# A change to a kernel

A Trainium2 kernel in raw Bass. Each change is traced through the code before it is run; then its result is given, and at the end why.

## The kernel

This version passes the check below. Parts that the changes do not touch are left out, as marked.

~~~python
import math
from contextlib import ExitStack
import concourse.bass as bass
from concourse import mybir
F32 = mybir.dt.float32
F32R = mybir.dt.float32r
U32 = mybir.dt.uint32
I32 = mybir.dt.int32
ALU = mybir.AluOpType
ACT = mybir.ActivationFunctionType
AX = mybir.AxisListType
P = 128
EPS = 1e-5
BIG = 3.0e38
MASKED = -1.0e30
TOP = 2
RSQRT_BITS = float(0x5F3759DF)
def build(nc, x, ctx_in, fside, wqkv, head_affine, rope, wo1, bo, wq2, wk2, wv2, wo2, gate_w, gate_up_w, down_w, out):
    B, S, D = x.shape
    H = 16
    HD = D // H
    E2 = wq2.shape[1]
    HD2 = E2 // H
    T = S // P
    KD = D // P
    SLOT = 32
    GH = P // SLOT
# ... lines 28 to 31 left out
    F = F2 // 2
    FT = F // P
    NT = B * T
# ... lines 35 to 40 left out
    TILES = (B * S * TOP + NE * (P - 1)) // P
    TILES += TILES % 2
    SPARE_TILES = TILES - B * S * TOP // P
    REGION = B * S + P
    SPARE = NE * REGION
    ROWS = SPARE + SPARE_TILES * P
    xs_dram = nc.dram_tensor("xs_dram", [ROWS, D], F32, kind="Internal").ap()
    ys_dram = nc.dram_tensor("ys_dram", [TILES * P, D], F32, kind="Internal").ap()
    with ExitStack() as ctx:
        def sb(name, shape, dt=F32):
            return ctx.enter_context(nc.sbuf_tensor(name, shape, dt))
        bank = ctx.enter_context(nc.psum_tensor("bank", [P, 8, 512], F32))
# ... lines 53 to 60 left out
        with ExitStack() as att:
            def sa(name, shape, dt=F32):
                return att.enter_context(nc.sbuf_tensor(name, shape, dt))
# ... lines 64 to 84 left out
            with nc.sbuf_tensor("qkv", [P, T, 3 * D], F32) as qkv:
# ... lines 86 to 121 left out
            scattered = att.enter_context(nc.semaphore("scattered"))
            with nc.semaphore("loaded") as loaded, nc.semaphore("pool_set") as pool_set, \
                    nc.semaphore("tab") as tab, \
                    nc.sbuf_tensor("btmp", [P, T, 2 * GH, HD], F32) as btmp, nc.Block() as block:
                LOADS = 12
# ... lines 127 to 174 left out
                def _(dve):
                    dve.wait_ge(loaded, 16 * LOADS)
                    HH = HD // 2
# ... lines 178 to 212 left out
            def ln_pool(pool, steps, root):
                pool.wait_ge(steps, 2 * T + 1)
                nc.gpsimd.tensor_tensor(rstd[:], rstd[:], half_neg[:, 0:T], ALU.pow).then_inc(root, 1)
            QKV_PARTS = ((0, 2 * D), (2 * D, 3 * D))
            def f32(ap):
                return ap.bitcast(F32)
            with ExitStack() as stage:
                def sem(name):
                    return stage.enter_context(nc.semaphore(name))
                xn0 = stage.enter_context(nc.sbuf_tensor("xn0", [P, T, D], F32))
                xT0 = stage.enter_context(nc.sbuf_tensor("xT0", [P, KD, S], F32))
# ... lines 224 to 227 left out
                def _(sp):
                    sp.dma_start(xa[:], x_v[0]).then_inc(x_in, 16)
                @block.gpsimd
                def _(pool):
                    ln_pool(pool, steps, root)
                @block.vector
                def _(dve):
                    ln_vector(dve, xa, xn0, lambda t: dve.wait_ge(x_in, 16), lambda: None, steps, root, xn_ready)
                @block.tensor
                def _(pe):
                    for k in range(KD):
                        for t in range(T):
                            if k == 0:
                                pe.wait_ge(xn_ready, t + 1)
                            mm = nc.tensor.transpose(bank[:, k, t * P:(t + 1) * P], xn0[:, t, k * P:(k + 1) * P], ident[:])
                        mm.then_inc(produced, 1)
                    pe.wait_ge(evacuated, KD)
                    for n in range(2 * T):
                        t, (lo, hi) = n // 2, QKV_PARTS[n % 2]
                        if n >= 6:
                            pe.wait_ge(evacuated, KD + n - 5)
                        for k in range(KD):
                            mm = nc.tensor.matmul(bank[:, 2 + n % 6, 0:hi - lo], xT0[:, k, t * P:(t + 1) * P], w_qkv[:, k, lo:hi],
                                                  start=(k == 0), stop=(k == KD - 1))
                        mm.then_inc(produced, 1)
                @block.scalar
                def _(act):
                    for k in range(KD):
                        act.wait_ge(produced, k + 1)
                        nc.scalar.copy(xT0[:, k, :], bank[:, k, :]).then_inc(evacuated, 1)
                    for n in range(2 * T):
                        t, (lo, hi) = n // 2, QKV_PARTS[n % 2]
                        act.wait_ge(produced, KD + n + 1)
                        nc.scalar.copy(qkv[:, t, lo:hi], bank[:, 2 + n % 6, 0:hi - lo]).then_inc(evacuated, 1)
            nc.all_engine_barrier(sems_to_clear=range(x_in.num, evacuated.num + 1))
            LEAD, VALUES_LAG = 4, 9
            U = H * T
            S_BANK, T_BANK, O_BANK, J_BANK = 0, 3, 5, 7
            NPS = 5
            def scatter(n):
                t, j = divmod(n, TOP)
                nc.gpsimd.indirect_dma_start(
                    out=xs_dram, out_offset=bass.IndirectOffsetOnAxis(ap=batch_slot[:, j, t:t + 1], axis=0),
                    in_=xn[:, t, :], in_offset=None).then_inc(scattered, 16)
            class Soft:
                def __init__(self, sem, keys, mask, scale):
                    self.keys, self.mask, self.scale = keys, mask, scale
                    self.scored = sem("scored")
                    self.masked = sem("masked")
                    self.exped = sem("exped")
                    self.inverted = sem("inverted")
                    self.normed = sem("normed")
                    self.turned = sem("turned")
                    self.high = sem("high")
                    self.low = sem("low")
                    self.valued = sem("valued")
                def mask_scores(self, dve, u):
                    dve.wait_ge(self.scored, u + 1)
                    if u >= 3:
                        dve.wait_ge(self.exped, u - 2)
                    n = self.keys(u)
                    nc.vector.tensor_tensor_reduce(s_sb[:, u % 3, 0:n], bank[:, S_BANK + u % 3, 0:n], self.mask(u), -self.scale,
                                                   BIG, ALU.add, ALU.min, negmax[:, u:u + 1]).then_inc(self.masked, 1)
                def exp(self, act, u):
                    act.wait_ge(self.masked, u + 1)
                    if u >= NPS:
                        act.wait_ge(self.turned, u - NPS + 1)
                    n = self.keys(u)
                    nc.scalar.activation(p_sb[:, u % NPS, 0:n], s_sb[:, u % 3, 0:n], ACT.Exp, bias=negmax[:, u:u + 1],
                                         scale=-1.0, accum_out=psum_row[:, u:u + 1]).then_inc(self.exped, 1)
                def invert(self, dve, u):
                    dve.wait_ge(self.exped, u + 1)
                    nc.vector.reciprocal(pinv[:, u:u + 1], psum_row[:, u:u + 1]).then_inc(self.inverted, 1)
                def norm(self, pool, u):
                    pool.wait_ge(self.inverted, u + 1)
                    n = self.keys(u)
                    nc.gpsimd.tensor_scalar(p_sb[:, u % NPS, 0:n], p_sb[:, u % NPS, 0:n], pinv[:, u:u + 1], 1.0,
                                            ALU.mult, ALU.mult).then_inc(self.normed, 1)
                def turn(self, pe, u):
                    pe.wait_ge(self.normed, u + 1)
                    if u >= 2:
                        pe.wait_ge(self.low, u - 1)
                    for kt in range(self.keys(u) // P):
                        mm = nc.tensor.transpose(bank[:, T_BANK + u % 2, kt * P:(kt + 1) * P],
                                                 p_sb[:, u % NPS, kt * P:(kt + 1) * P], ident[:])
                    mm.then_inc(self.turned, 1)
                def halves(self, u, dst):
                    h, t = divmod(u, T)
                    n = self.keys(u) // P
                    return (dst[:, h % 2, 0:n, t * P:(t + 1) * P],
                            bank[:, T_BANK + u % 2, 0:n * P].rearrange("p (k q) -> p k q", k=n))
                def move_high(self, act, u):
                    act.wait_ge(self.turned, u + 1)
                    if u >= 2 * T:
                        act.wait_ge(self.valued, (u // T - 1) * T)
                    dst, src = self.halves(u, pH)
                    nc.scalar.copy(dst, src).then_inc(self.high, 1)
                def move_low(self, dve, u):
                    dve.wait_ge(self.high, u + 1)
                    dst, src = self.halves(u, pL)
                    nc.vector.tensor_tensor(dst, src, f32(self.halves(u, pH)[0]), ALU.subtract).then_inc(self.low, 1)
                def values(self, pe, n, stationary, rows, first_key_only):
                    h, kt = divmod(n, T)
                    if kt == 0:
                        pe.wait_ge(self.low, (h + 1) * T)
                    lo = kt * P if first_key_only else 0
                    for part in (pH, pL):
                        mm = nc.tensor.matmul(bank[0:rows, O_BANK + h % 2, lo:S], stationary(h, kt), part[:, h % 2, kt, lo:S],
                                              start=(kt == 0 and part is pH), stop=(kt == T - 1 and part is pL))
                    mm.then_inc(self.valued, 1)
            def self_attention():
                with ExitStack() as stage:
                    def sem(name):
                        return stage.enter_context(nc.semaphore("s_" + name))
                    def ss(name, shape, dt=F32):
                        return stage.enter_context(nc.sbuf_tensor(name, shape, dt))
                    v_pad = ss("v_pad", [P, T, H, SLOT], F32R)
                    tok = ss("tok", [P, T, 3, GH, SLOT], F32R)
                    qkT = ss("qkT", [P, 2, 3, S], F32R)
                    cen = ss("cen", [P, T, 2 * GH, HD])
                    tmp = ss("tmp", [P, T, 2 * GH, HD])
                    rq = ss("rq", [P, T, 2 * GH, HD])
                    hsum = ss("hsum", [P, T * 2 * GH])
                    hvar = ss("hvar", [P, T * 2 * GH])
                    hstd = ss("hstd", [P, T * 2 * GH])
                    first = c_in = sem("c_in")
                    m_in, v_high, v_low, rope_steps, first_low = sem("m_in"), sem("v_high"), sem("v_low"), sem("rope_steps"), sem("first_low")
                    split_high, split_low, qk_turned, qk_moved = sem("split_high"), sem("split_low"), sem("qk_turned"), sem("qk_moved")
                    soft = Soft(sem, lambda u: (u % T + 1) * P,
                                lambda u: causal[:, S - u % T * P:S - u % T * P + (u % T + 1) * P], SCALE1)
                    biased, stored = sem("biased"), sem("stored")
                    last = stored
                    block = stage.enter_context(nc.Block())
                    UG = GH * T
                    HH = HD // 2
                    NEWTON = [step + str(n) for n in range(3) for step in ("square", "times", "better")]
                    PARTS = ["sum", "center", "squares", "squares_sum", "variance", "shift", "guess", "half", *NEWTON,
                             "scale", "sin0", "sin1", "cos", "add", "beta"]
                    ROPE_UP_TO = {0: "sum", 1: "center", 2: "squares", 4: "guess", 5: "times0", 6: "better1", 7: "better2",
                                  8: "sin1", 9: "add", 10: "beta"}
                    SPLIT_AT, TURN_AT = 11, 13
                    BIAS_AT = 4
                    SCATTER_AT = {g * UG + 4 * n + 2: g * 2 + n for g in range(G1) for n in range(2)}
                    def turn_bank(g, a):
                        return J_BANK if g else O_BANK + a
                    def lower(engine, a):
                        side = slice(HD, 2 * HD) if a < 2 else slice(0, HD)
                        high = slice(0, HD) if a < 2 else slice(HD, 2 * HD)
                        return engine.tensor_tensor(tok[:, :, a, :, side], rq[:, :, min(a, 1) * GH:(min(a, 1) + 1) * GH, :],
                                                    f32(tok[:, :, a, :, high]), ALU.subtract)
                    def group(g):
                        return qkv[:, :, 2 * GH * HD * g:2 * GH * HD * (g + 1)]
                    @block.sync
                    def _(sp):
                        one = bass.ds(b, 1)
                        sp.dma_start(mb[:], m_v[one].rearrange("a p t d -> p (a t) d")).then_inc(m_in, 16)
                        sp.wait_ge(biased, T)
                        sp.dma_start(cb[:], c_v[one].rearrange("a p t d -> p (a t) d")).then_inc(c_in, 16)
                        sp.wait_ge(c_in, 16)
                        sp.wait_ge(m_in, 16)
                    @block.vector
                    def _(dve):
                        def rope(g, part):
                            k = PARTS.index(part)
                            if g or k:
                                dve.wait_ge(rope_steps, len(PARTS) * g + k)
                            x4 = group(g).rearrange("p t (h d) -> p t h d", d=HD)
                            flat = lambda a: a[:].rearrange("p t h d -> p (t h) d")
                            wide = lambda a: a[:, :, None].to_broadcast([P, T * 2 * GH, HD])
                            if part == "sum":
                                ins = nc.vector.tensor_reduce(hsum[:].rearrange("p (t h) -> p t h", t=T), x4, AX.X, ALU.add)
                            elif part == "center":
                                ins = nc.vector.scalar_tensor_tensor(cen[:].rearrange("p t h d -> p t h d"), wide(hsum).rearrange(
                                    "p (t h) d -> p t h d", t=T), -1.0 / HD, x4, ALU.mult, ALU.add)
                            elif part == "squares":
                                ins = nc.vector.tensor_tensor(tmp[:], cen[:], cen[:], ALU.mult)
                            elif part == "squares_sum":
# ... lines 405 to 407 left out
                            elif part == "shift":
                                ins = nc.vector.tensor_scalar(hstd[:].bitcast(I32), hvar[:].bitcast(I32), 1, None, ALU.logical_shift_right)
                            elif part == "guess":
                                ins = nc.vector.tensor_scalar(hstd[:].bitcast(I32), hstd[:].bitcast(I32), -1.0, RSQRT_BITS, ALU.mult, ALU.add)
                            elif part == "half":
                                ins = nc.vector.tensor_scalar(hvar[:], hvar[:], -0.5, None, ALU.mult)
                            elif part.startswith("square"):
                                ins = nc.vector.tensor_tensor(hsum[:], hstd[:], hstd[:], ALU.mult)
                            elif part.startswith("times"):
                                ins = nc.vector.tensor_tensor(hsum[:], hsum[:], hvar[:], ALU.mult)
                            elif part.startswith("better"):
                                ins = nc.vector.scalar_tensor_tensor(hstd[:], hsum[:], 1.5, hstd[:], ALU.add, ALU.mult)
                            elif part == "scale":
                                ins = nc.vector.tensor_tensor(flat(cen), flat(cen), wide(hstd), ALU.mult)
                            elif part in ("sin0", "sin1"):
                                half = int(part[-1])
                                cols = slice(half * HH, (half + 1) * HH)
                                ins = nc.vector.tensor_tensor(flat(tmp)[:, :, cols], flat(cen)[:, :, 1 - half:HD:2],
                                                              flat(gsin)[:, :, cols], ALU.mult)
                            elif part == "cos":
                                ins = nc.vector.tensor_tensor(cen[:], cen[:], gcos[:], ALU.mult)
                            elif part == "add":
                                ins = nc.vector.tensor_tensor(cen[:], cen[:], tmp[:], ALU.add)
                            else:
                                if g >= 2:
                                    dve.wait_ge(split_low, 3 * (g - 1))
                                ins = nc.vector.tensor_tensor(rq[:], cen[:], bsum[:], ALU.add)
                            ins.then_inc(rope_steps, 1)
                        for part in PARTS:
                            rope(0, part)
                        done = 0
                        for a in range(3):
                            dve.wait_ge(split_high, a // 2 + 1)
                            lower(nc.vector, a).then_inc(first_low, 1)
                        for i in range(U + LEAD + 1):
                            if i < U:
                                soft.mask_scores(dve, i)
                            if 1 <= i <= U:
                                soft.invert(dve, i - 1)
                            if LEAD + 1 <= i:
                                soft.move_low(dve, i - LEAD - 1)
                            g, k = divmod(i, UG)
                            if g < G1 - 1:
                                end = PARTS.index(ROPE_UP_TO[k]) + 1 if k in ROPE_UP_TO else done
                                for part in PARTS[done:end]:
                                    rope(g + 1, part)
                                done = end % len(PARTS)
                    @block.gpsimd
                    def _(pool):
                        v = qkv[:, :, 2 * D:3 * D].rearrange("p t (h d) -> p t h d", d=HD)
                        pool.wait_ge(v_high, 1)
                        for t in range(T):
                            nc.gpsimd.tensor_tensor(v_pad[:, t, :, HD:2 * HD], v[:, t], f32(v_pad[:, t, :, 0:HD]),
                                                    ALU.subtract).then_inc(v_low, 1)
                        for i in range(U + 1):
                            if i >= 1:
                                soft.norm(pool, i - 1)
                            if BIAS_AT <= i < BIAS_AT + T:
                                t = i - BIAS_AT
                                nc.gpsimd.tensor_tensor(xb[:, t, :], xa[:, t, :], b_o[:], ALU.add).then_inc(biased, 1)
                            g, k = divmod(i, UG)
                            if g < G1 - 1:
                                a = k - SPLIT_AT
                                if 0 <= a < 3:
                                    pool.wait_ge(split_high, 2 * (g + 1) + a // 2 + 1)
                                    lower(nc.gpsimd, a).then_inc(split_low, 1)
                            if i in SCATTER_AT:
                                scatter(SCATTER_AT[i])
                    @block.scalar
                    def _(act):
                        def split_upper(g):
                            act.wait_ge(rope_steps, len(PARTS) * (g + 1))
                            if g:
                                act.wait_ge(qk_turned, 3 * g)
                            nc.scalar.copy(tok[:, :, 0:2, :, 0:HD].rearrange("p t a h d -> p t (a h) d"), rq[:]).then_inc(split_high, 1)
                            nc.scalar.copy(tok[:, :, 2, :, HD:2 * HD], rq[:, :, GH:2 * GH, :]).then_inc(split_high, 1)
                        def move_qk(g, a):
                            act.wait_ge(qk_turned, 3 * g + a + 1)
                            if g >= 2:
                                act.wait_ge(soft.scored, UG * (g - 1))
                            nc.scalar.copy(qkT[:, g % 2, a, :], bank[:, turn_bank(g, a), :]).then_inc(qk_moved, 1)
                        def store(h):
                            g, i = divmod(h, GH)
                            act.wait_ge(soft.valued, T * (h + 1))
                            nc.scalar.copy(o1T[SLOT * i:SLOT * (i + 1), g, :], bank[0:SLOT, O_BANK + h % 2, :]).then_inc(stored, 1)
                        nc.scalar.copy(v_pad[:, :, :, 0:HD], qkv[:, :, 2 * D:3 * D].rearrange("p t (h d) -> p t h d", d=HD)
                                       ).then_inc(v_high, 1)
                        split_upper(0)
                        for a in range(3):
                            move_qk(0, a)
                        for i in range(U + VALUES_LAG + 1):
                            if i < U:
                                soft.exp(act, i)
                            if LEAD <= i < U + LEAD:
                                soft.move_high(act, i - LEAD)
                            g, k = divmod(i, UG)
                            if g < G1 - 1:
                                if k == SPLIT_AT:
                                    split_upper(g + 1)
                                if TURN_AT <= k < TURN_AT + 3:
                                    move_qk(g + 1, k - TURN_AT)
                            n = i - VALUES_LAG
                            if n >= 1 and n % T == 0:
                                store(n // T - 1)
                    @block.tensor
                    def _(pe):
                        def turn_qk(g, a):
                            if g == 0:
                                pe.wait_ge(first_low, a + 1)
                            else:
                                pe.wait_ge(split_low, 3 * (g - 1) + a + 1)
                                pe.wait_ge(qk_moved, 3 * g + a)
                            for t in range(T):
                                mm = nc.tensor.transpose(bank[:, turn_bank(g, a), t * P:(t + 1) * P],
                                                         f32(tok[:, t, a, :, :].rearrange("p h d -> p (h d)")), ident[:])
                            mm.then_inc(qk_turned, 1)
                        def scores(u):
                            h, t = divmod(u, T)
                            g, i = divmod(h, GH)
                            if u % UG == 0:
                                pe.wait_ge(qk_moved, 3 * (g + 1))
                            if u >= 3:
                                pe.wait_ge(soft.masked, u - 2)
                            part = slice(SLOT * i, SLOT * (i + 1))
                            n = max(soft.keys(u), 2 * P)
                            for k in (1, 2):
                                mm = nc.tensor.matmul(bank[:, S_BANK + u % 3, 0:n], qkT[part, g % 2, 0, t * P:(t + 1) * P],
                                                      qkT[part, g % 2, k, 0:n], start=(k == 1), stop=(k == 2))
                            mm.then_inc(soft.scored, 1)
                        for a in range(3):
                            turn_qk(0, a)
                        for i in range(U + VALUES_LAG):
                            if i < U:
                                scores(i)
                            if LEAD <= i < U + LEAD:
                                soft.turn(pe, i - LEAD)
                            n = i - VALUES_LAG
                            if n >= 0:
                                h = n // T
                                if n == 0:
                                    pe.wait_ge(v_low, T)
                                if n % T == 0 and h >= 2:
                                    pe.wait_ge(stored, h - 1)
                                soft.values(pe, n, lambda h, kt: v_pad[:, kt, h, :], SLOT, True)
                            g, k = divmod(i, UG)
                            if g < G1 - 1 and TURN_AT <= k < TURN_AT + 3:
                                turn_qk(g + 1, k - TURN_AT)
                nc.all_engine_barrier(sems_to_clear=range(first.num, last.num + 1))
            def project_pair(w, src, j, ks=range(KD)):
                for k in ks:
                    mm = nc.tensor.matmul(bank[:, J_BANK, :], w[:, k, j * P:(j + 1) * P], src[:, k, :],
                                          start=(k == 0), stop=(k == KD - 1))
                return mm
            LOWER, UPPER = slice(0, P // 2), slice(P // 2, P)
            def k_high(j, done):
                for i, part in enumerate((LOWER, UPPER)):
                    nc.scalar.copy(kH[part, j % 2, i, :], bank[part, J_BANK, :]).then_inc(done, 1)
            def k_low(j, done):
                for i, part in enumerate((LOWER, UPPER)):
                    nc.vector.tensor_tensor(kL[part, j % 2, :], bank[part, J_BANK, :], f32(kH[part, j % 2, i, :]),
                                            ALU.subtract).then_inc(done, 1)
            def k_twice(sp, j, done):
                for i, (src, dst) in enumerate(((LOWER, UPPER), (UPPER, LOWER))):
                    sp.dma_start(f32(kH[dst, j % 2, i, :]), f32(kH[src, j % 2, i, :])).then_inc(done, 16)
            def middle(v2s):
                with ExitStack() as stage:
                    def sem(name):
                        return stage.enter_context(nc.semaphore("m_" + name))
# ... lines 576 to 581 left out
                    VJ = 2 * T
                    @block.sync
                    def _(sp):
                        sp.wait_ge(k_is_high, 2)
                        k_twice(sp, 0, k_is_twice)
                        sp.wait_ge(k_is_twice, 32)
                    @block.gpsimd
                    def _(pool):
                        ln_pool(pool, steps, root)
# ... lines 591 to 620 left out
                    def v_half(n, side):
                        t, half = divmod(n, 2)
                        heads = H // 2
                        return v2s[:, t, half * heads:(half + 1) * heads, side * HD2:(side + 1) * HD2]
# ... lines 625 to 639 left out
                        def v_lower(n):
                            dve.wait_ge(v_high, n + 1)
                            nc.vector.tensor_tensor(v_half(n, 1), bank[:, 6 + n % 2, :].rearrange("p (h d) -> p h d", d=HD2),
                                                    f32(v_half(n, 0)), ALU.subtract).then_inc(v_low, 1)
# ... lines 644 to 656 left out
            def cross_attention(v2s):
                with ExitStack() as stage:
                    def sem(name):
                        return stage.enter_context(nc.semaphore("c_" + name))
                    def ss(name, shape, dt=F32):
                        return stage.enter_context(nc.sbuf_tensor(name, shape, dt))
# ... lines 663 to 667 left out
                    k_is_twice = [sem("k_twice0"), sem("k_twice1")]
                    soft = Soft(sem, lambda u: S, lambda u: mb[:, u % T, :], 1.0)
                    low_out, stored = sem("low_out"), sem("stored")
                    last = stored
                    block = stage.enter_context(nc.Block())
                    UG = GH2 * T
                    K_AT, Q_AT = 0, UG // 2
                    K_END, Q_END = K_AT + KD - 1, Q_AT + KD - 1
                    @block.sync
                    def _(sp):
                        sp.dma_start(xa[:], x_v[bass.ds(b_next, 1)].rearrange("a p t d -> p (a t) d")).then_inc(x_in, 16)
                        for j in range(1, G2):
                            sp.wait_ge(k_is_high, 2 * j)
                            k_twice(sp, j, k_is_twice[j % 2])
                        sp.wait_ge(x_in, 16)
                    @block.tensor
                    def _(pe):
                        def scores(u):
                            h, t = divmod(u, T)
                            j, i = divmod(h, GH2)
                            if u % UG == 0:
                                pe.wait_ge(q_low, 2 * (j + 1))
                                if j:
                                    pe.wait_ge(k_is_low, 2 * j)
                                    pe.wait_ge(k_is_twice[j % 2], 32 * ((j + 1) // 2))
                            if u >= 3:
                                pe.wait_ge(soft.masked, u - 2)
                            mine = (LOWER, UPPER)[i]
                            dst = bank[:, S_BANK + u % 3, :]
                            q = qS[:, j % 2, i, t * P:(t + 1) * P]
                            nc.tensor.matmul(dst, q, kH[:, j % 2, i, :], start=True, stop=False)
                            nc.tensor.matmul(dst, q[mine], kL[mine, j % 2, :], start=False, stop=True).then_inc(soft.scored, 1)
                        project_pair(w_q2, xT, 0).then_inc(q_made, 1)
                        for i in range(U + VALUES_LAG):
                            if i < U:
                                scores(i)
                            if LEAD <= i < U + LEAD:
                                soft.turn(pe, i - LEAD)
                            j, k = divmod(i, UG)
                            if j < G2 - 1 and K_AT <= k <= K_END:
                                if k == K_AT and j:
                                    pe.wait_ge(q_low, 2 * (j + 1))
                                mm = project_pair(w_k2, cT, j + 1, [k - K_AT])
                                if k == K_END:
                                    mm.then_inc(k_made, 1)
                            if j < G2 - 1 and Q_AT <= k <= Q_END:
                                if k == Q_AT:
                                    pe.wait_ge(k_is_low, 2 * (j + 1))
                                mm = project_pair(w_q2, xT, j + 1, [k - Q_AT])
                                if k == Q_END:
                                    mm.then_inc(q_made, 1)
                            n = i - VALUES_LAG
                            if n >= 0:
                                h = n // T
                                if n % T == 0 and h >= 2:
                                    pe.wait_ge(stored, h - 1)
                                soft.values(pe, n, lambda h, kt: v2s[:, kt, h, :], P, False)
                    @block.scalar
                    def _(act):
                        def q_upper(j):
                            act.wait_ge(q_made, j + 1)
                            if j >= 2:
                                act.wait_ge(soft.scored, UG * (j - 1))
                            for i, part in enumerate((LOWER, UPPER)):
                                nc.scalar.copy(qS[part, j % 2, i, :], bank[part, J_BANK, :]).then_inc(q_high, 1)
                        def k_upper(j):
                            act.wait_ge(k_made, j)
                            if j >= 2:
                                act.wait_ge(soft.scored, UG * (j - 1))
                            k_high(j, k_is_high)
                        def lower_out(h):
                            act.wait_ge(soft.valued, T * (h + 1))
                            if h:
                                act.wait_ge(stored, h)
                            nc.scalar.copy(out_low[:], bank[UPPER, O_BANK + h % 2, :]).then_inc(low_out, 1)
                        q_upper(0)
                        for i in range(U + VALUES_LAG + 1):
                            if i < U:
                                soft.exp(act, i)
                            if LEAD <= i < U + LEAD:
                                soft.move_high(act, i - LEAD)
                            j, k = divmod(i, UG)
                            if j < G2 - 1 and k == K_END:
                                k_upper(j + 1)
                            if j < G2 - 1 and k == Q_END:
                                q_upper(j + 1)
                            n = i - VALUES_LAG
                            if n >= 1 and n % T == 0:
                                lower_out(n // T - 1)
                    @block.vector
                    def _(dve):
                        def q_lower(j):
                            for i, (src, dst) in enumerate(((LOWER, UPPER), (UPPER, LOWER))):
                                dve.wait_ge(q_high, 2 * j + i + 1)
                                nc.vector.tensor_tensor(qS[dst, j % 2, i, :], bank[src, J_BANK, :], f32(qS[src, j % 2, i, :]),
                                                        ALU.subtract).then_inc(q_low, 1)
                        def k_lower(j):
                            dve.wait_ge(k_is_high, 2 * j)
                            k_low(j, k_is_low)
                        def store(h):
                            dve.wait_ge(low_out, h + 1)
                            nc.vector.tensor_tensor(o2T[(LOWER, UPPER)[h % 2], h // 2, :], bank[LOWER, O_BANK + h % 2, :],
                                                    out_low[:], ALU.add).then_inc(stored, 1)
                        q_lower(0)
                        for i in range(U + VALUES_LAG + 2):
                            if i < U:
                                soft.mask_scores(dve, i)
                            if 1 <= i <= U:
                                soft.invert(dve, i - 1)
                            if LEAD + 1 <= i < U + LEAD + 1:
                                soft.move_low(dve, i - LEAD - 1)
                            j, k = divmod(i, UG)
                            if j < G2 - 1 and k == K_END + 1:
                                k_lower(j + 1)
                            if j < G2 - 1 and k == Q_END + 1:
                                q_lower(j + 1)
                            n = i - VALUES_LAG - 1
                            if n >= 1 and n % T == 0:
                                store(n // T - 1)
                    @block.gpsimd
                    def _(pool):
                        for u in range(U):
                            soft.norm(pool, u)
                nc.all_engine_barrier(sems_to_clear=range(first.num, last.num + 1))
            def route():
                with ExitStack() as stage:
                    def sem(name):
                        return stage.enter_context(nc.semaphore("r_" + name))
                    xna = stage.enter_context(nc.sbuf_tensor("xna", [P, T, D], F32))
                    xTa = stage.enter_context(nc.sbuf_tensor("xTa", [P, KD, S], F32))
                    first = projected = sem("projected")
                    added, steps, root, xn_ready = sem("added"), sem("steps"), sem("root"), sem("xn_ready")
                    steps_a, root_a, xna_ready = sem("steps_a"), sem("root_a"), sem("xna_ready")
                    turned, moved, logits, picked, exped = sem("turned"), sem("moved"), sem("logits"), sem("picked"), sem("exped")
                    turned_a, moved_a, qkv_made, qkv_moved = sem("turned_a"), sem("moved_a"), sem("qkv_made"), sem("qkv_moved")
                    chosen_ready, ranked, slotted, saved = sem("chosen"), sem("ranked"), sem("slotted"), sem("saved")
                    last = saved
                    block = stage.enter_context(nc.Block())
                    ROUTER_BANK, RANK_BANK, TOTAL_BANK = 0, 1, 2
                    @block.sync
                    def _(sp):
                        sp.wait_ge(added, T)
                        sp.dma_start(out_b[bass.ds(b, 1)].rearrange("a p t d -> p (a t) d"), xb[:]).then_inc(saved, 16)
                        sp.wait_ge(saved, 16)
                    @block.gpsimd
                    def _(pool):
                        ln_pool(pool, steps_a, root_a)
                        ln_pool(pool, steps, root)
                    @block.tensor
                    def _(pe):
                        def turn(src, ready, done):
                            for k in range(KD):
                                for t in range(T):
                                    if k == 0:
                                        pe.wait_ge(ready, t + 1)
                                    mm = nc.tensor.transpose(bank[:, 4 + k, t * P:(t + 1) * P], src[:, t, k * P:(k + 1) * P], ident[:])
                                mm.then_inc(done, 1)
                        def project(n):
                            t, (lo, hi) = n // 2, QKV_PARTS[n % 2]
                            if n >= 2:
                                pe.wait_ge(qkv_moved, n - 1)
                            for k in range(KD):
                                mm = nc.tensor.matmul(bank[:, 6 + n % 2, 0:hi - lo], xTa[:, k, t * P:(t + 1) * P], w_qkv[:, k, lo:hi],
                                                      start=(k == 0), stop=(k == KD - 1))
                            mm.then_inc(qkv_made, 1)
                        for t in range(T):
# ... lines 834 to 837 left out
                            if t == 1:
                                turn(xna, xna_ready, turned_a)
                        pe.wait_ge(moved_a, KD)
                        for n in range(T):
                            project(n)
                        turn(xn, xn_ready, turned)
                        project(T)
                        pe.wait_ge(moved, KD)
# ... lines 846 to 857 left out
                    def _(act):
                        def move(n):
                            t, (lo, hi) = n // 2, QKV_PARTS[n % 2]
                            act.wait_ge(qkv_made, n + 1)
                            nc.scalar.copy(qkv[:, t, lo:hi], bank[:, 6 + n % 2, 0:hi - lo]).then_inc(qkv_moved, 1)
# ... lines 863 to 873 left out
                        for t in range(T):
                            nc.scalar.activation(ew[:, t, :], top[:, t, 0:TOP], ACT.Exp, bias=ntop[:, t:t + 1], scale=1.0
                                                 ).then_inc(exped, 1)
                        for n in range(T + 2, 2 * T):
# ... lines 878 to 887 left out
                        def step(ins):
                            nonlocal n
                            n += 1
                            ins.then_inc(picked, 1)
                            dve.wait_ge(picked, n)
# ... lines 893 to 927 left out
            with nc.Fori(0, B) as b:
                b_next = (b + 1) % B
                self_attention()
                with ExitStack() as cross:
                    v2s = cross.enter_context(nc.sbuf_tensor("v2s", [P, T, H, 2 * HD2], F32R))
# ... lines 933 to 935 left out
            with nc.semaphore("pad_steps") as pad_steps, nc.semaphore("pad_ready") as pad_ready, \
                    nc.semaphore("padded") as padded, nc.Block() as block:
                @block.vector
                def _(dve):
                    nc.vector.tensor_tensor(pad_f[:], used[:], region[:], ALU.add).then_inc(pad_steps, 1)
                    dve.wait_ge(pad_steps, 1)
                    nc.vector.tensor_scalar(pad_f[:], pad_f[:], lane[:], None, ALU.add).then_inc(pad_steps, 1)
                    dve.wait_ge(pad_steps, 2)
                    nc.vector.tensor_copy(pad_row[:], pad_f[:]).then_inc(pad_ready, 1)
                @block.gpsimd
                def _(pool):
                    for n in range(T * TOP):
                        scatter(n)
                    pool.wait_ge(pad_ready, 1)
                    pool.wait_ge(scattered, 16 * (SPARE_TILES + T * TOP * (B + 1)))
                    for e in range(NE):
                        pool.indirect_dma_start(
                            out=xs_dram, out_offset=bass.IndirectOffsetOnAxis(ap=pad_row[:, e:e + 1], axis=0),
                            in_=zeros[:], in_offset=None).then_inc(padded, 16)
                    pool.wait_ge(padded, 16 * NE)
        with ExitStack() as moe:
            def sm(name, shape, dt=F32):
                return moe.enter_context(nc.sbuf_tensor(name, shape, dt))
# ... lines 959 to 982 left out
            with ExitStack() as sems:
                def sem(name):
                    return sems.enter_context(nc.semaphore(name))
# ... lines 986 to 992 left out
                XT_BANK, GATE_BANK, UP_BANK, HT_BANK, DOWN_BANK = 0, 1, 3, 5, 6
                PAIRS = TILES // 2
# ... lines 995 to 1012 left out
                    def load(i, q):
                        row = pool.value_load(row_of[0:1, bass.ds(i, 1)], min_val=0, max_val=ROWS - P)
                        pool.dma_start(xs[:, q, :], xs_dram[bass.ds(row, P), :]).then_inc(loaded[q], 16)
# ... lines 1016 to 1022 left out
                def _(pe):
                    def turn(i, q):
                        pe.wait_ge(loaded[q], 16 * i)
                        for k in range(KD):
                            mm = nc.tensor.transpose(bank[:, XT_BANK, k * P:(k + 1) * P], xs[:, q, k * P:(k + 1) * P], ident[:])
                        mm.then_inc(turned, 1)
                    def expert(i):
                        return pe.value_load(expert_of[0:1, bass.ds(i, 1)], min_val=0, max_val=NE - 1)
                    def widen(q, e, first_bank, column, done):
                        for k in range(KD):
                            mm = nc.tensor.matmul(bank[:, first_bank + q, :], xsT[:, q, k * P:(k + 1) * P],
                                                  w_gu[:, bass.ds(e * KD + k, 1), column:column + F].rearrange("p a f -> p (a f)"),
                                                  start=(k == 0), stop=(k == KD - 1))
                        mm.then_inc(done, 1)
                    def turn_hidden(i, q):
                        pe.wait_ge(hidden, i + 2)
                        for f in range(FT):
                            mm = nc.tensor.transpose(bank[:, HT_BANK, f * P:(f + 1) * P], hid[:, q, f * P:(f + 1) * P], ident[:])
                        mm.then_inc(h_turned, 1)
                    def down(i, q, e):
                        pe.wait_ge(hidT_ready, i + 1)
                        pe.wait_ge(ys_ready, i + 1)
                        for f in range(FT):
                            mm = nc.tensor.matmul(bank[:, DOWN_BANK + q, 0:D], hidT[:, q, f * P:(f + 1) * P],
                                                  w_dn[:, bass.ds(e * FT + f, 1), :].rearrange("p a d -> p (a d)"),
                                                  start=(f == 0), stop=(f == FT - 1))
                        mm.then_inc(downed, 1)
                    pe.wait_ge(map_ready, 1)
                    turn(1, 0)
                    pe.wait_ge(xsT_ready, 1)
                    pe.wait_ge(w_in, 48)
                    e = expert(0)
                    widen(0, e, GATE_BANK, 0, gated)
                    turn(1, 1)
                    widen(0, e, UP_BANK, F, upped)
                    def tile_step(it, j, last=False):
                        i = 2 * it + j
                        q, r = j, 1 - j
                        e, e_next = expert(i), expert(i + 1)
                        pe.wait_ge(xsT_ready, i + 2)
                        widen(r, e_next, GATE_BANK, 0, gated)
                        turn_hidden(i, q)
                        if not last:
                            turn(it + 2, q)
                        widen(r, e_next, UP_BANK, F, upped)
                        down(i, q, e)
# ... lines 1069 to 1076 left out
                    def move_x(i, q):
                        act.wait_ge(turned, i + 1)
                        nc.scalar.copy(xsT[:, q, :], bank[:, XT_BANK, 0:KD * P]).then_inc(xsT_ready, 1)
                    def silu(i, q):
                        act.wait_ge(gated, i + 1)
                        act.wait_ge(hidden, i)
                        nc.scalar.activation(sil[:, q, :], bank[:, GATE_BANK + q, :], ACT.Silu).then_inc(silued, 1)
                    def move_y(it, j):
                        act.wait_ge(downed, 2 * it + j + 1)
                        act.wait_ge(stored[j], 16 * it + 16)
                        nc.scalar.copy(ys[:, j, :], bank[:, DOWN_BANK + j, 0:D]).then_inc(ys_ready, 1)
# ... lines 1088 to 1101 left out
                def _(dve):
                    n = 0
                    def step(ins):
                        nonlocal n
                        n += 1
                        ins.then_inc(map_steps, 1)
                        dve.wait_ge(map_steps, n)
                    LOG_P = P.bit_length() - 1
# ... lines 1110 to 1131 left out
                    def multiply(i, q):
                        dve.wait_ge(silued, i + 1)
                        dve.wait_ge(upped, i + 1)
                        nc.vector.tensor_tensor(hid[:, q, :], bank[:, UP_BANK + q, :], sil[:, q, :], ALU.mult).then_inc(hidden, 1)
                    def move_hidden(i, q):
                        dve.wait_ge(h_turned, i + 1)
                        nc.vector.tensor_copy(hidT[:, q, :], bank[:, HT_BANK, :]).then_inc(hidT_ready, 1)
# ... lines 1139 to 1155 left out
            RING = 4
            yg = sm("yg", [P, RING, TOP, D])
            with ExitStack() as sems:
                def sem(name):
                    return sems.enter_context(nc.semaphore(name))
# ... lines 1161 to 1164 left out
                def _(pool):
                    for t in range(NT):
                        if t >= RING:
                            pool.wait_ge(combined, TOP * (t - RING + 1))
                        for j in range(TOP):
                            pool.indirect_dma_start(
                                out=yg[:, t % RING, j, :], out_offset=None, in_=ys_dram,
                                in_offset=bass.IndirectOffsetOnAxis(ap=ys_row[:, j, t:t + 1], axis=0)).then_inc(gathered[t % RING], 16)
                @block.vector
                def _(dve):
                    for t in range(NT):
                        dve.wait_ge(gathered[t % RING], 16 * TOP * (t // RING + 1))
                        for j in range(TOP):
                            if j:
                                dve.wait_ge(combined, TOP * t + j)
                            nc.vector.scalar_tensor_tensor(x_all[:, t, :], yg[:, t % RING, j, :], share[:, t, j:j + 1],
                                                           x_all[:, t, :], ALU.mult, ALU.add).then_inc(combined, 1)
                @block.sync
                def _(sp):
                    for b in range(B):
                        sp.wait_ge(combined, TOP * T * (b + 1))
                        sp.dma_start(out_v[:, b * T:(b + 1) * T, :], x_all[:, b * T:(b + 1) * T, :]).then_inc(out_done, 16)
                    sp.wait_ge(out_done, 16 * B)
def kernel(x, ctx_1024, fside_Bx1xSxS2_0, L0_attn_Wq, L0_attn_Wk, L0_attn_Wv, L0_attn_q_gamma, L0_attn_q_beta,
# ... lines 1189 to 1194 left out
    B, S, D = x.shape
    HD = D // 16
    as_np = lambda a: np.ascontiguousarray(np.asarray(a))
    theta = np.arange(S)[:, None] * np.exp(-np.arange(0, HD, 2) / HD * math.log(10000.0))[None, :]
    cos, sin = np.repeat(np.cos(theta), 2, axis=1), np.repeat(np.sin(theta), 2, axis=1)
    sin[:, :HD // 2] *= -1.0
    rope = np.stack([cos, sin]).astype(np.float32)
    wo1 = np.repeat(as_np(L0_attn_Wo).T.reshape(16, 1, HD, D), 2, axis=1)
    wq, wk = (as_np(w).T.reshape(D, 4, D // 4) for w in (L0_attn_Wq, L0_attn_Wk))
# ... lines 1204 to 1214 left out
    args = [nc.dram_tensor(k, a.shape, mybir.dt.from_np(a.dtype), kind="ExternalInput").ap() for k, a in arrays.items()]
    args.append(nc.dram_tensor("out_dram", x.shape, F32, kind="ExternalOutput").ap())
# ... lines 1217 to 1219 left out
~~~

## The check

Each version is built for the chip and then run in the instruction-level simulator with its race detector on. The run must end, and the outputs must be finite and agree with the reference within bounds. A version can fail by a data race, a semaphore race, a deadlock, NaN or inf, wrong values, a read of memory that it has not written, or a refusal by the build. The simulator fills memory that was never written with NaN and refuses most reads of bytes that still belong to an earlier tile.

## Change 1, to the kernel above

~~~diff
--- before.py
+++ after.py
@@ -260,7 +260,7 @@
                         act.wait_ge(produced, KD + n + 1)
                         nc.scalar.copy(qkv[:, t, lo:hi], bank[:, 2 + n % 6, 0:hi - lo]).then_inc(evacuated, 1)
             nc.all_engine_barrier(sems_to_clear=range(x_in.num, evacuated.num + 1))
-            LEAD, VALUES_LAG = 4, 9
+            TURN_LAG, HIGH_LAG, LOW_LAG, VALUES_LAG = 4, 3, 4, 9
             U = H * T
             S_BANK, T_BANK, O_BANK, J_BANK = 0, 3, 5, 7
             NPS = 5
@@ -439,13 +439,13 @@
                         for a in range(3):
                             dve.wait_ge(split_high, a // 2 + 1)
                             lower(nc.vector, a).then_inc(first_low, 1)
-                        for i in range(U + LEAD + 1):
+                        for i in range(U + LOW_LAG):
                             if i < U:
                                 soft.mask_scores(dve, i)
                             if 1 <= i <= U:
                                 soft.invert(dve, i - 1)
-                            if LEAD + 1 <= i:
-                                soft.move_low(dve, i - LEAD - 1)
+                            if i >= LOW_LAG:
+                                soft.move_low(dve, i - LOW_LAG)
                             g, k = divmod(i, UG)
                             if g < G1 - 1:
                                 end = PARTS.index(ROPE_UP_TO[k]) + 1 if k in ROPE_UP_TO else done
@@ -498,8 +498,8 @@
                         for i in range(U + VALUES_LAG + 1):
                             if i < U:
                                 soft.exp(act, i)
-                            if LEAD <= i < U + LEAD:
-                                soft.move_high(act, i - LEAD)
+                            if HIGH_LAG <= i < U + HIGH_LAG:
+                                soft.move_high(act, i - HIGH_LAG)
                             g, k = divmod(i, UG)
                             if g < G1 - 1:
                                 if k == SPLIT_AT:
@@ -539,8 +539,8 @@
                         for i in range(U + VALUES_LAG):
                             if i < U:
                                 scores(i)
-                            if LEAD <= i < U + LEAD:
-                                soft.turn(pe, i - LEAD)
+                            if TURN_LAG <= i < U + TURN_LAG:
+                                soft.turn(pe, i - TURN_LAG)
                             n = i - VALUES_LAG
                             if n >= 0:
                                 h = n // T
@@ -701,8 +701,8 @@
                         for i in range(U + VALUES_LAG):
                             if i < U:
                                 scores(i)
-                            if LEAD <= i < U + LEAD:
-                                soft.turn(pe, i - LEAD)
+                            if TURN_LAG <= i < U + TURN_LAG:
+                                soft.turn(pe, i - TURN_LAG)
                             j, k = divmod(i, UG)
                             if j < G2 - 1 and K_AT <= k <= K_END:
                                 if k == K_AT and j:
@@ -744,8 +744,8 @@
                         for i in range(U + VALUES_LAG + 1):
                             if i < U:
                                 soft.exp(act, i)
-                            if LEAD <= i < U + LEAD:
-                                soft.move_high(act, i - LEAD)
+                            if HIGH_LAG <= i < U + HIGH_LAG:
+                                soft.move_high(act, i - HIGH_LAG)
                             j, k = divmod(i, UG)
                             if j < G2 - 1 and k == K_END:
                                 k_upper(j + 1)
@@ -774,8 +774,8 @@
                                 soft.mask_scores(dve, i)
                             if 1 <= i <= U:
                                 soft.invert(dve, i - 1)
-                            if LEAD + 1 <= i < U + LEAD + 1:
-                                soft.move_low(dve, i - LEAD - 1)
+                            if LOW_LAG <= i < U + LOW_LAG:
+                                soft.move_low(dve, i - LOW_LAG)
                             j, k = divmod(i, UG)
                             if j < G2 - 1 and k == K_END + 1:
                                 k_lower(j + 1)
~~~

### Trace

1. Hunks, in order.
 - Constants: `LEAD, VALUES_LAG = 4, 9` becomes `TURN_LAG, HIGH_LAG, LOW_LAG, VALUES_LAG = 4, 3, 4, 9`. No buffer, bank or semaphore is added.
 - `self_attention`, vector: `move_low` goes from `i - 5` to `i - 4`, and the trip count from U+5 to U+4. It touches `pL`, `pH`, banks 3 and 4, `high`, `low`.
 - `self_attention`, scalar: `move_high` goes from `i - 4` to `i - 3`. It touches `pH`, banks 3 and 4, `turned`, `valued`, `high`.
 - `self_attention`, tensor: `turn` stays at `i - 4` under a new name.
 - `cross_attention`, tensor, scalar, vector: the same three shifts.

2. Sizes. `nc.scalar.copy(xT0[:, k, :], bank[:, k, :])` copies 512 columns into S columns, so S = 512 and T = S // P = 4. GH = 128 // 32 = 4, so `UG = GH * T` = 16 in self-attention. H = 16, so U = 64. The definition of G1 is left out, but sixteen heads in groups of four give four groups. `SCATTER_AT` agrees: 2 * G1 scatters cover T * TOP = 8. So `g < G1 - 1` holds for g = 0.

3. Do the shifts remove an ordering over data? All waits live inside the `Soft` methods and are unchanged: `move_high` still waits `self.turned, u + 1`, and for u >= 8 also `self.valued, (u // T - 1) * T`. `move_low` still waits `self.high, u + 1`, and `turn` still waits `self.low, u - 1`. Bank T_BANK + u % 2 is thus written only after the second reader of unit u-2 has finished. The order of units on each engine is also kept, so no race arises from the shift. What changes is where these waits sit between other work of the same queue.

4. Loop ends. Vector: i runs 0..67, `move_low(i - 4)` covers 0..63. Scalar: `HIGH_LAG <= i < U + HIGH_LAG` covers 0..63 within 74 trips. Tensor: `turn` covers 0..63. Every unit is still handled once.

5. First trips. Scalar at i = 3 issues `exp(3)` and then `move_high(0)`, which needs `turned >= 1`. `turn(0)` is on tensor at i = 4, behind `scores(4)`. That waits `soft.masked, u - 2` = 2, from vector trips 0 and 1. `turn(0)` needs `normed >= 1`, hence `exp(0)` and `invert(0)`, both already behind. So scalar trip i now depends on tensor trip i+1. Can tensor trip i+1 depend on something scalar does after its `move_high` in trip i?

6. Vector trip i, against the same cycle: `move_low(i - 4)` needs `high >= i - 3`, which scalar gives in trip i-1 after tensor trip i's `turn(i - 4)`. Tensor trip i's scores need masks only up to unit i-3, from earlier vector trips. Vector `invert(i - 1)` needs `exp(i - 1)`, which precedes `move_high(i - 4)` on scalar. These steady waits close without a cycle.

7. Scalar trip 11: `move_high(8)` needs `turned >= 9` and `valued >= 4`. Tensor trip 12 supplies both: `scores(12)`, `turn(8)`, `values(3)`. `scores(12)` needs `masked >= 10` and `turn(8)` needs `low >= 7`, so neither needs the rest of scalar trip 11. Then `split_upper(1)` runs, waiting on `rope_steps`, whose "beta" is in vector trip 10. This trip goes through.

8. Scalar trips 13 and 14 carry `move_qk(1, 0)` and `move_qk(1, 1)`, after `move_high(10)` and `move_high(11)`.
 - `turn_qk(1, 0)` is in tensor trip 13, needing `split_low >= 1` from pool trip 11 and `qk_moved >= 3`, which group 0 gave.
 - Tensor trip 14 does `scores(14)`, `turn(10)`, values, then `turn_qk(1, 1)` waiting `qk_moved >= 4`. `turn(10)` comes first, so scalar trip 13 passes `move_high(10)` and does `move_qk(1, 0)`: the count is 4.
 - Tensor trip 15 does `scores(15)`, `turn(11)`, `values(6)`, then `turn_qk(1, 2)` waiting `qk_moved >= 5`. Scalar trip 14 passes on `turn(11)` and raises it to 5.

 After tensor trip 15, `qk_turned` is 6 and `turned` is 12.

9. Scalar trip 15. `exp(15)` needs `masked >= 16` and `turned >= 11`; both are reachable. Next is `soft.move_high(act, i - HIGH_LAG)` = `move_high(12)`, with `act.wait_ge(self.turned, u + 1)`, so `turned >= 13`. Only after that does the code reach `if TURN_AT <= k < TURN_AT + 3: move_qk(g + 1, k - TURN_AT)`, with k = 15, giving `move_qk(1, 2)`, the increment that makes `qk_moved` 6.

10. Tensor trip 16. The thirteenth `turned` comes from `turn(12)`, at i = 12 + TURN_LAG = 16. The trip begins with `scores(16)`: u % UG = 0, g = 1, so `pe.wait_ge(qk_moved, 3 * (g + 1))` waits for 6. The count is 5. `turn(12)` follows this wait in the same tensor block.

11. The cycle: tensor waits at `scores(16)` for `move_qk(1, 2)`; scalar holds `move_qk(1, 2)` behind `move_high(12)`; `move_high(12)` waits for `turn(12)`; `turn(12)` is behind `scores(16)`. Could another instruction raise either count? `turned` is incremented only in `turn`, on tensor; `qk_moved` only in `move_qk`, on scalar. The Trainium skill's architecture page gives each engine its own instruction stream and program counter, joined only by semaphores, so neither stream skips its wait. With the old lag, scalar trip 15 needed only `turn(11)`, from tensor trip 15, and no cycle existed.

12. Cross-attention has its own shifts, and part of its setup is left out; it is reached only after `self_attention` ends, so it cannot fail first.

13. Weighing: no race, illegal operand or out-of-range index came out of the moved calls. The circular wait at unit 16 depends only on program order and fixed counts, so it holds on every schedule, in the first batch. The forecast is a hang with tensor at `qk_moved >= 6` and scalar at `turned >= 13`.

Verdict before the run: it deadlocks (chance of passing: 2 in 100).

### Result

The version deadlocked.

~~~text
DeadlockException: Deadlock detected!
simulate(): machine quiescent with 8 timeline(s) still parked — deadlock:
  Core 0: PE waits for ACT, ACT waits for PE.
  The program has branches, so an instruction said to be still to come may never run.
  Core 0: PE is stuck at I-1751 (EventSemaphore, just before kernel.py:534): s_qk_moved (Sem119) is 5 and must be >= 6. ACT I-1156 (TensorCopy, kernel.py:488) adds 1 on each pass of its loop, and ACT is stuck in that loop at I-1243; 11 more instructions would add to it.
  Core 0: ACT is stuck at I-1243 (EventSemaphore, just before kernel.py:324): s_turned (Sem125) is 12 and must be >= 13. PE I-1631 (Matmult, kernel.py:311) adds 1 on each pass of its loop, and PE is stuck in that loop at I-1751; 63 more instructions would add to it.
  Core 0: SP is stuck at I-2321 (EventSemaphore): barrier_Pool_Activation_PE_DVE_SP_release (Sem97) is 0 and must be >= 1. PL I-2324 (EventSemaphore, just before kernel.py:555) would add 4, but comes 70 instructions after I-1022, where PL is stuck; 11 more instructions would add to it.
  Core 0: DVE is stuck at I-529 (EventSemaphore, just before kernel.py:289): s_scored (Sem120) is 16 and must be >= 17. PE I-1619 (Matmult, kernel.py:534) adds 1 on each pass of its loop, and PE is stuck in that loop at I-1751; 63 more instructions would add to it.
  Core 0: PL is stuck at I-1022 (TensorScalarPtr, kernel.py:304): s_inverted (Sem123) is 15 and must be >= 16. DVE I-390 (Reciprocal, kernel.py:300) a
~~~

## Trying a fix

Steps 9 to 11 found this fault. PE is stuck with `s_qk_moved` at 5, needing 6; ACT with `s_turned` at 12, needing 13. A repair must issue `move_qk(1, 2)` ahead of `move_high(12)` on scalar, which leaves the shortened lag alone.

~~~diff
--- before.py
+++ after.py
@@ -499,6 +499,4 @@
                             if i < U:
                                 soft.exp(act, i)
-                            if HIGH_LAG <= i < U + HIGH_LAG:
-                                soft.move_high(act, i - HIGH_LAG)
                             g, k = divmod(i, UG)
                             if g < G1 - 1:
@@ -507,4 +505,6 @@
                                 if TURN_AT <= k < TURN_AT + 3:
                                     move_qk(g + 1, k - TURN_AT)
+                            if HIGH_LAG <= i < U + HIGH_LAG:
+                                soft.move_high(act, i - HIGH_LAG)
                             n = i - VALUES_LAG
                             if n >= 1 and n % T == 0:
~~~

`move_qk(1, 2)` now needs only tensor trip 15, so `scores(16)` passes and `turn(12)` and `values(7)` release `move_high(12)`; trips 31 and 47 follow suit. `split_upper` needs vector trip 10, which needs highs from scalar trip 9. No wait or count changes. Cross-attention remains the risk: its group inputs, with the likely KD of 2, come from scalar trips 1 and 5 of eight, early enough for the next group's scores. Chance of passing: 93 in 100.

The patched version passed the check.

The run confirms that the new scalar order ends the circular wait, with the lags, waits and counts kept; the patched version was not run on a chip. It cures the fault. In the trips with `split_upper` or `move_qk`, `move_high` now waits behind them.

The try's "must issue" is too strong: putting `soft.turn` and `soft.values` before `scores(i)` on tensor would break the same cycle (not run). The try's cross-attention trips rest on sizes whose definitions are left out.

## Why change 1 failed

The deciding rule comes from the code, program order and semaphore counts: a wait cannot be met by an increment that stands, on another engine, behind a wait for something still to come here. The Trainium skill's architecture page adds that the engines meet only through semaphores.

Before the change, scalar trip 15 ran `move_high(11)`, fed by tensor trip 15, ahead of `scores(16)`.

The same streams and waits would hang a chip (not run).

The trace in hindsight. The forecast was right. Steps 9 to 11 decided it, and they hold. Step 2 took G1 as four from the head count, with `SCATTER_AT` in agreement, its definition being left out; the cycle needs only `g < G1 - 1` at g = 0, and the count of 5, past the 3 that group 0 gives, bears that out. Step 12 left cross-attention untested; the failing run does not reach it, and the patched version runs it with the same shifted lags and passes.

To carry over. When a lag is shortened so that one engine's copy waits for a later trip of another engine, take the boundary trips where a group starts. Check that nothing this engine issues after the copy is awaited by the other, directly or through a third engine, before the instruction that the copy needs.
